# Attention phase: output staging tiles move into the carved buffer, and a two-slot tile with sync-queue DMAs fills OT_all

A Trainium2 kernel in raw Bass, reviewed for correctness before it was run.

## The reference

~~~python
import numpy as np
import jax
import jax.numpy as jnp
def _softmax(x, axis=-1):
    return jax.nn.softmax(x, axis=axis)
def _gelu(x):
    return jax.nn.gelu(x, approximate=True)
def _silu(x):
    return jax.nn.silu(x)
def _sigmoid(x):
    return jax.nn.sigmoid(x)
def _layernorm(x, axis=-1, eps=1e-05):
    m = jnp.mean(x, axis=axis, keepdims=True)
    v = jnp.var(x, axis=axis, keepdims=True)
    return (x - m) / jnp.sqrt(v + eps)
def _scatter_add(tgt, idx, src, axis=0):
    return tgt.at[idx].add(src)
def _segment_sum(src, seg, n):
    return jax.ops.segment_sum(src, seg, n)
kernel_name = 'mk_prb_d2_jaxref_r8_787103'
def setup_inputs(seed: int=0):
    np.random.seed(seed)
    _w = jnp.asarray
    def _L0_attn_setup():
        import jax, jax.numpy as jnp
        import numpy as np
        import math
        B, S, D, H = (4, 256, 128, 16)
        HD = D // H
        key = jax.random.key(seed)
        ks = jax.random.split(key, 9)
        scale = 1.0 / math.sqrt(D)
        inputs = jax.random.normal(ks[0], (B, S, D), dtype=jnp.float32)
        W_q = jax.random.uniform(ks[1], (H, D, HD), minval=-scale, maxval=scale)
        b_q = jax.random.uniform(ks[2], (H, HD), minval=-scale, maxval=scale)
        W_k = jax.random.uniform(ks[3], (H, D, HD), minval=-scale, maxval=scale)
        b_k = jax.random.uniform(ks[4], (H, HD), minval=-scale, maxval=scale)
        W_v = jax.random.uniform(ks[5], (H, D, HD), minval=-scale, maxval=scale)
        b_v = jax.random.uniform(ks[6], (H, HD), minval=-scale, maxval=scale)
        W_o = jax.random.uniform(ks[7], (D, D), minval=-scale, maxval=scale)
        b_o = jax.random.uniform(ks[8], (D,), minval=-scale, maxval=scale)
        return {'inputs': inputs, 'W_q': W_q, 'b_q': b_q, 'W_k': W_k, 'b_k': b_k, 'W_v': W_v, 'b_v': b_v, 'W_o': W_o, 'b_o': b_o}
    _L0_attn_in = _L0_attn_setup()
    def _L0_ffn_setup():
        import jax, jax.numpy as jnp
        import numpy as np
        from jax import lax
        T, B, I, M, O = (32, 64, 128, 128, 128)
        def _xavier(key, shape):
            fan_out, fan_in = shape
            limit = float(np.sqrt(6.0 / (fan_in + fan_out)))
            return jax.random.uniform(key, shape, jnp.float32, -limit, limit)
        key = jax.random.key(seed)
        ks = jax.random.split(key, 9)
        x = jax.random.normal(ks[0], (T, B, I), jnp.float32)
        return {'x': x, 'wf': _xavier(ks[1], (M, I)), 'uf': _xavier(ks[2], (M, M)), 'bf': jnp.zeros((M,), jnp.float32), 'wi': _xavier(ks[3], (M, I)), 'ui': _xavier(ks[4], (M, M)), 'bi': jnp.zeros((M,), jnp.float32), 'wc': _xavier(ks[5], (M, I)), 'uc': _xavier(ks[6], (M, M)), 'bc': jnp.zeros((M,), jnp.float32), 'wo': _xavier(ks[7], (O, I)), 'uo': _xavier(ks[8], (O, M)), 'bo': jnp.zeros((O,), jnp.float32), 'in_c': jnp.zeros((M,), jnp.float32)}
    _L0_ffn_in = _L0_ffn_setup()
    def _L1_attn_setup():
        import jax, jax.numpy as jnp
        import numpy as np
        EMBED_DIM = 128
        NUM_HEADS = 16
        HEAD_DIM = EMBED_DIM // NUM_HEADS
        MAX_REL = 16
        key = jax.random.key(seed)
        ks = jax.random.split(key, 7)
        T, B, E = (128, 4, EMBED_DIM)
        scale = 1.0 / np.sqrt(E)
        return {'query': jax.random.normal(ks[0], (T, B, E), jnp.float32), 'in_proj_weight': jax.random.normal(ks[1], (3 * E, E), jnp.float32) * scale, 'in_proj_bias': jnp.zeros((3 * E,), jnp.float32), 'rel_k_table': jax.random.uniform(ks[2], (2 * MAX_REL + 1, HEAD_DIM), jnp.float32), 'rel_v_table': jax.random.uniform(ks[3], (2 * MAX_REL + 1, HEAD_DIM), jnp.float32), 'out_w': jax.random.normal(ks[4], (E, E), jnp.float32) * scale, 'out_b': jnp.zeros((E,), jnp.float32)}
    _L1_attn_in = _L1_attn_setup()
    def _L1_ffn_setup():
        import jax, jax.numpy as jnp
        import numpy as np
        S, B, H, I, E = (64, 2, 128, 352, 8)
        key = jax.random.key(seed)
        ks = jax.random.split(key, 5)
        return {'hidden_states': jax.random.normal(ks[0], (S, B, H), dtype=jnp.float32), 'router_w': jax.random.normal(ks[1], (E, H), dtype=jnp.float32) * 0.02, 'gate_w': jax.random.normal(ks[2], (E, I, H), dtype=jnp.float32) * 0.02, 'up_w': jax.random.normal(ks[3], (E, I, H), dtype=jnp.float32) * 0.02, 'down_w': jax.random.normal(ks[4], (E, H, I), dtype=jnp.float32) * 0.02}
    _L1_ffn_in = _L1_ffn_setup()
    _d = {'L0_attn_inputs': _L0_attn_in['inputs'], 'L0_attn_W_q': _L0_attn_in['W_q'], 'L0_attn_b_q': _L0_attn_in['b_q'], 'L0_attn_W_k': _L0_attn_in['W_k'], 'L0_attn_b_k': _L0_attn_in['b_k'], 'L0_attn_W_v': _L0_attn_in['W_v'], 'L0_attn_b_v': _L0_attn_in['b_v'], 'L0_attn_W_o': _L0_attn_in['W_o'], 'L0_attn_b_o': _L0_attn_in['b_o'], 'L0_ffn_wf': _L0_ffn_in['wf'], 'L0_ffn_uf': _L0_ffn_in['uf'], 'L0_ffn_bf': _L0_ffn_in['bf'], 'L0_ffn_wi': _L0_ffn_in['wi'], 'L0_ffn_ui': _L0_ffn_in['ui'], 'L0_ffn_bi': _L0_ffn_in['bi'], 'L0_ffn_wc': _L0_ffn_in['wc'], 'L0_ffn_uc': _L0_ffn_in['uc'], 'L0_ffn_bc': _L0_ffn_in['bc'], 'L0_ffn_wo': _L0_ffn_in['wo'], 'L0_ffn_uo': _L0_ffn_in['uo'], 'L0_ffn_bo': _L0_ffn_in['bo'], 'L0_ffn_in_c': _L0_ffn_in['in_c'], 'L1_attn_in_proj_weight': _L1_attn_in['in_proj_weight'], 'L1_attn_in_proj_bias': _L1_attn_in['in_proj_bias'], 'L1_attn_rel_k_table': _L1_attn_in['rel_k_table'], 'L1_attn_rel_v_table': _L1_attn_in['rel_v_table'], 'L1_attn_out_w': _L1_attn_in['out_w'], 'L1_attn_out_b': _L1_attn_in['out_b'], 'L1_ffn_router_w': _L1_ffn_in['router_w'], 'L1_ffn_gate_w': _L1_ffn_in['gate_w'], 'L1_ffn_up_w': _L1_ffn_in['up_w'], 'L1_ffn_down_w': _L1_ffn_in['down_w']}
    _x0 = _d['L0_attn_inputs']
    _d['L0_attn_inputs'] = jax.random.normal(jax.random.fold_in(jax.random.key(seed), 1), (16, 512, 128), dtype=_x0.dtype)
    del _x0
    return _d
def reference(L0_attn_inputs, L0_attn_W_q, L0_attn_b_q, L0_attn_W_k, L0_attn_b_k, L0_attn_W_v, L0_attn_b_v, L0_attn_W_o, L0_attn_b_o, L0_ffn_wf, L0_ffn_uf, L0_ffn_bf, L0_ffn_wi, L0_ffn_ui, L0_ffn_bi, L0_ffn_wc, L0_ffn_uc, L0_ffn_bc, L0_ffn_wo, L0_ffn_uo, L0_ffn_bo, L0_ffn_in_c, L1_attn_in_proj_weight, L1_attn_in_proj_bias, L1_attn_rel_k_table, L1_attn_rel_v_table, L1_attn_out_w, L1_attn_out_b, L1_ffn_router_w, L1_ffn_gate_w, L1_ffn_up_w, L1_ffn_down_w):
    def _L0_attn_ref(inputs, W_q, b_q, W_k, b_k, W_v, b_v, W_o, b_o):
        import jax, jax.numpy as jnp
        import numpy as np
        import math
        B, S, D, H = (4, 256, 128, 16)
        HD = D // H
        seq_len = inputs.shape[1]
        head_dim = W_q.shape[-1]
        q = jnp.einsum('bsd,hde->bhse', inputs, W_q) + b_q[None, :, None, :]
        k = jnp.einsum('bsd,hde->bhse', inputs, W_k) + b_k[None, :, None, :]
        v = jnp.einsum('bsd,hde->bhse', inputs, W_v) + b_v[None, :, None, :]
        scores = jnp.einsum('bhse,bhte->bhst', q, k) / math.sqrt(head_dim)
        causal = jnp.tril(jnp.ones((seq_len, seq_len), dtype=bool))
        scores = jnp.where(causal[None, None], scores, -jnp.inf)
        attn = jax.nn.softmax(scores, axis=-1)
        wv = jnp.einsum('bhst,bhte->bshe', attn, v).reshape(inputs.shape[0], seq_len, -1)
        return wv @ W_o.T + b_o
    def _L0_ffn_ref(x, wf, uf, bf, wi, ui, bi, wc, uc, bc, wo, uo, bo, in_c):
        import jax, jax.numpy as jnp
        import numpy as np
        from jax import lax
        T, B, I, M, O = (32, 64, 128, 128, 128)
        def _xavier(key, shape):
            fan_out, fan_in = shape
            limit = float(np.sqrt(6.0 / (fan_in + fan_out)))
            return jax.random.uniform(key, shape, jnp.float32, -limit, limit)
        batch = x.shape[1]
        c0 = jnp.broadcast_to(in_c, (batch, in_c.shape[0]))
        def step(c, xt):
            ft = jax.nn.sigmoid(xt @ wf.T + c @ uf.T + bf)
            it = jax.nn.sigmoid(xt @ wi.T + c @ ui.T + bi)
            gt = jnp.tanh(xt @ wc.T + c @ uc.T + bc)
            c = ft * c + it * gt
            return (c, None)
        c_final, _ = lax.scan(step, c0, x)
        h = jnp.tanh(jnp.einsum('tbi,oi->tbo', x, wo) + c_final @ uo.T + bo)
        return h
    def _L1_attn_ref(query, in_proj_weight, in_proj_bias, rel_k_table, rel_v_table, out_w, out_b):
        import jax, jax.numpy as jnp
        import numpy as np
        EMBED_DIM = 128
        NUM_HEADS = 16
        HEAD_DIM = EMBED_DIM // NUM_HEADS
        MAX_REL = 16
        T, B, E = query.shape
        H, d = (NUM_HEADS, HEAD_DIM)
        scaling = d ** (-0.5)
        qkv = jnp.einsum('tbe,fe->tbf', query, in_proj_weight) + in_proj_bias
        q, k, v = jnp.split(qkv, 3, axis=-1)
        q = q * scaling
        def to_heads(x):
            return x.reshape(T, B * H, d).transpose(1, 0, 2)
        q, k, v = (to_heads(q), to_heads(k), to_heads(v))
        pos = jnp.arange(T)
        dist = pos[None, :] - pos[:, None]
        idx = jnp.clip(dist, -MAX_REL, MAX_REL) + MAX_REL
        rel_k = rel_k_table[idx]
        rel_v = rel_v_table[idx]
        scores = jnp.einsum('nqd,nkd->nqk', q, k) + jnp.einsum('nqd,qkd->nqk', q, rel_k)
        probs = jax.nn.softmax(scores, axis=-1)
        attn = jnp.einsum('nqk,nkd->nqd', probs, v) + jnp.einsum('nqk,qkd->nqd', probs, rel_v)
        attn = attn.transpose(1, 0, 2).reshape(T, B, E)
        out = jnp.einsum('tbe,fe->tbf', attn, out_w) + out_b
        return out
    def _L1_ffn_ref(hidden_states, router_w, gate_w, up_w, down_w):
        import jax, jax.numpy as jnp
        import numpy as np
        S, B, H, I, E = (64, 2, 128, 352, 8)
        router_logits = jnp.einsum('sbh,eh->sbe', hidden_states, router_w)
        routing_indices = jnp.argmax(router_logits, axis=-1)
        out = jnp.zeros_like(hidden_states)
        for e in range(E):
            mask = (routing_indices == e)[..., None]
            xe = jnp.where(mask, hidden_states, 0.0)
            g = jnp.einsum('sbh,ih->sbi', xe, gate_w[e])
            u = jnp.einsum('sbh,ih->sbi', xe, up_w[e])
            ye = jnp.einsum('sbi,hi->sbh', jax.nn.silu(g) * u, down_w[e])
            out = out + jnp.where(mask, ye, 0.0)
        return out
    x = L0_attn_inputs
    xn = _layernorm(x, axis=-1)
    x = x + _L0_attn_ref(xn, L0_attn_W_q, L0_attn_b_q, L0_attn_W_k, L0_attn_b_k, L0_attn_W_v, L0_attn_b_v, L0_attn_W_o, L0_attn_b_o) + _L0_ffn_ref(xn, L0_ffn_wf, L0_ffn_uf, L0_ffn_bf, L0_ffn_wi, L0_ffn_ui, L0_ffn_bi, L0_ffn_wc, L0_ffn_uc, L0_ffn_bc, L0_ffn_wo, L0_ffn_uo, L0_ffn_bo, L0_ffn_in_c)
    xn = _layernorm(x, axis=-1)
    x = x + _L1_attn_ref(xn, L1_attn_in_proj_weight, L1_attn_in_proj_bias, L1_attn_rel_k_table, L1_attn_rel_v_table, L1_attn_out_w, L1_attn_out_b) + _L1_ffn_ref(xn, L1_ffn_router_w, L1_ffn_gate_w, L1_ffn_up_w, L1_ffn_down_w)
    return x
_drawn_inputs = setup_inputs
def setup_inputs(seed=0):
    import zlib
    import numpy as np
    out = dict(_drawn_inputs(seed))
    spreads = {'L0_ffn_bf': (0.0, 0.592),
     'L0_ffn_bi': (0.0, 0.594),
     'L0_ffn_bc': (0.0, 0.1),
     'L0_ffn_bo': (0.0, 0.1),
     'L0_ffn_in_c': (0.0, 0.8),
     'L1_attn_in_proj_bias': (0.0, 0.502),
     'L1_attn_out_b': (0.0, 0.533)}
    factors = {'L0_attn_W_q': 4.587,
     'L0_attn_b_q': 8.0,
     'L0_attn_W_k': 4.567,
     'L0_attn_b_k': 64.0,
     'L1_ffn_router_w': 8.0,
     'L1_ffn_gate_w': 7.911,
     'L1_ffn_up_w': 7.859,
     'L1_ffn_down_w': 7.86,
     'L1_attn_rel_k_table': 3.753,
     'L1_attn_rel_v_table': 3.549}
    for name, (base, spread) in spreads.items():
        noise = np.random.default_rng([zlib.crc32(name.encode()), seed]).standard_normal(out[name].shape)
        drawn = base * np.exp(spread * noise) if base else spread * noise
        out[name] = jnp.asarray(drawn.astype(out[name].dtype))
    for name, factor in factors.items():
        out[name] = (out[name] * factor).astype(out[name].dtype)
    return out
~~~

## The kernel before

This version passed the check below.

Parts that the change does not touch are left out, as marked.

~~~python
import math
from contextlib import ExitStack
import numpy as np
import concourse.bass as bass
from concourse import mybir
F32 = mybir.dt.float32
BF16 = mybir.dt.bfloat16
F16 = mybir.dt.float16
I32 = mybir.dt.int32
ALU = mybir.AluOpType
ACT = mybir.ActivationFunctionType
AX = mybir.AxisListType
P = 128
B = 16
S = 512
D = 128
NST = S // P
NH = 16
HD = D // NH
HG = 4
NG = NH // HG
GW = HG * HD
NREL = 33
MAXREL = 16
NE = 8
FI = 352
FC = [128, 128, 96]
NTILE = B * NST
NBLK = NTILE + NE
EPS = 1e-5
SCALE = float(HD) ** -0.5
NEG = -1.0e30
BS = 8
NBT = P // BS
NPAIR = NH // 2
GW1 = 2 * HD
NG1 = NST * NPAIR
CHUNKS = [[(3, 0)], [(2, 0), (0, 3 * P)], [(1, 0)]]
GU = 2 * len(CHUNKS)
BU = NG * GU
NU = 2 * BU
LAG_T = 2
LAG_M = 3
LAG_S = 12
LAG_V = 16
LAG_O = 17
LAG_NORM = 18
NQ = S // 32
RING = 4
PRING = 6
NROW = 6 * HD
Q_PARTS, K_PARTS = (0, 0, 0, 1, 1, 2), (0, 1, 2, 0, 1, 0)
GAIN = 10 * math.log(2)
NB = 2 * NG + 2
# ... lines 55 to 57 left out
APART = []
def linker(eng, signal):
    state = {"base": 0, "n": 0}
    def link(ins, apart=False):
        state["n"] += 1
        ins.then_inc(signal, 1)
# ... lines 64 to 79 left out
def program(nc, a, out):
    with ExitStack() as ctx:
        def sem(name):
            return ctx.enter_context(nc.semaphore(name))
        def sb(where, name, shape, dt=F32):
            return where.enter_context(nc.sbuf_tensor(name, shape, dt))
        def ps(where, name, shape, dt=F32):
            return where.enter_context(nc.psum_tensor(name, shape, dt))
        APART[:] = [sem("apart")]
        q_stack = nc.dram_tensor("q_stack", [B, 2, 6, HD * NPAIR, S], BF16, kind="Internal").ap()
        k_stack = nc.dram_tensor("k_stack", [B, 2, 6, HD * NPAIR, S], BF16, kind="Internal").ap()
        v_stack = nc.dram_tensor("v_stack", [B, P, NH * NST * GW], BF16, kind="Internal").ap()
        q1_parts = nc.dram_tensor("q1_parts", [NST, 3, D, NBT * P], BF16, kind="Internal").ap()
        k1_parts = nc.dram_tensor("k1_parts", [NST, 3, D, NBT * P], BF16, kind="Internal").ap()
        r1_parts = nc.dram_tensor("r1_parts", [NST, 3, 2, P, NBT * P], BF16, kind="Internal").ap()
        sorted_x = nc.dram_tensor("sorted_x", [NBLK * P, D], F32, kind="Internal").ap()
        sorted_y = nc.dram_tensor("sorted_y", [NBLK * P, D], F32, kind="Internal").ap()
        ident = sb(ctx, "ident", [P, P])
        X = sb(ctx, "X", [P, B, NST, D])
        HX = sb(ctx, "HX", [P, B, NST, D])
        BIG = sb(ctx, "BIG", [P, 3, B * S])
# ... lines 101 to 105 left out
        LOG = sb(ctx, "LOG", [P, NTILE, NE])
        pos = sb(ctx, "pos", [P, NTILE], I32)
        eb = sb(ctx, "eb", [1, NBLK], I32)
        attn_space = ExitStack()
        OT_all = sb(attn_space, "OT_all", [P, B, S])
        WC = sb(attn_space, "WC", [P, D])
        carved = [0]
        o_carved = [0]
        def carve(shape, dt=F32, of_o=False):
            n = int(np.prod(shape[1:])) * (1 if dt == F32 else 2) // (1 if dt == F32 else 4)
            used = o_carved if of_o else carved
            at = used[0]
            used[0] += n
            if of_o:
                assert used[0] <= B * S
                v = OT_all[:, :, :].rearrange("p b s -> p (b s)")[:, at:at + n]
            else:
                assert used[0] <= 3 * B * S
# ... lines 124 to 128 left out
        QS, KS = carve([P, 2, NPAIR, S], BF16), carve([P, 2, NPAIR, S], BF16)
        VG = carve([P, 2, NG, NST, HG, GW], BF16)
        EM = carve([P, 4, P], BF16)
        after_stacks = carved[0]
        pa = ExitStack()
        WN = ("wq", "wk", "wv", "wf", "wi", "wc", "wo", "uf", "ui", "uc", "uo")
        W_all = carve([P, len(WN), D])
        W = {n: W_all[:, i, :] for i, n in enumerate(WN)}
# ... lines 137 to 140 left out
        XN, XNT = carve([P, 2, 4, D]), carve([P, 2, S])
        QK = carve([P, 2, 2, S])
        RES = carve([P, 2, S])
        PARTS = carve([P, 2, 2, 3, S], BF16, of_o=True)
        VS = carve([P, 2, NG, NST, HG, GW], BF16, of_o=True)
# ... lines 146 to 148 left out
        TG, CA = carve([P, 3, S]), carve([P, 2, S])
        NZ = 4
# ... lines 151 to 170 left out
        NWA = 5
        def two_steps(eng, body):
            with eng.Fori(0, B // 2 - 1) as i:
                body(i * 2, 0, False)
                body(i * 2 + 1, 1, False)
            body(B - 2, 0, False)
            body(B - 1, 1, True)
        def v_part(s, t):
# ... lines 179 to 181 left out
        def b_tiles(t, b):
            return t[:, bass.ds(b, 1)].rearrange("p a n d -> p (a n) d")
        def load_stacks(sp, n, s):
            for stack, tile in ((q_stack, QS), (k_stack, KS)):
                for ab in range(2):
                    rows = stack[bass.ds(n, 1), ab].rearrange("a r (d h) s -> (a r d) (h s)", d=HD)
                    sp.dma_start(tile[64 * ab:64 * ab + NROW, s].rearrange("p h s -> p (h s)"), rows)\
                      .then_inc(stack_in[s], 16)
        def load_values(sp, n, s):
            sp.dma_start(VG[:, s].rearrange("p g k h x -> p (g k h x)"),
                         v_stack[bass.ds(n, 1)].rearrange("a p x -> (a p) x")).then_inc(stack_in[s], 16)
        with nc.Block() as block:
            @block.sync
            def _(sp):
                def load_x(b, s):
                    sp.dma_start(b_tiles(X, b), a["x"][bass.ds(b, 1)].rearrange("a (n p) d -> p (a n) d", p=P))\
                      .then_inc(x_in[s], 16)
                load_x(0, 0)
# ... lines 200 to 205 left out
                for half in range(2):
                    for n, (src, r0) in enumerate((("ident", 0), ("ident", 64), ("mask", 0), ("mask", 64))):
                        sp.dma_start(EMf[64 * half:64 * half + 64, n, :], a[src][r0:r0 + 64, :]).then_inc(const_in, 16)
                def body(b, s, last):
                    if not isinstance(b, int):
                        wait_apart(sp, x_in[s], b * 8 + (16 - 8 * s))
                        load_x(b + 2, s)
                    for n, (stack, order) in enumerate(((q_stack, Q_PARTS), (k_stack, K_PARTS))):
                        sp.wait_ge(parts_ready, b * 2 + (n + 5))
                        for ab in range(2):
                            part = PARTS[64 * ab:64 * ab + 64, s, n]
                            for r0, r1 in ((0, 3), (3, 5), (5, 6)):
                                t0 = order[r0]
                                src = part[:, t0:t0 + (r1 - r0)] if n else part[:, t0:t0 + 1].to_broadcast([64, r1 - r0, S])
                                sp.dma_start(stack[bass.ds(b, 1), ab, r0:r1].rearrange("a r x s -> x (a r) s"), src)\
                                  .then_inc(parts_stored[s], 16)
                    sp.wait_ge(v2_ready, b + 2)
                    sp.dma_start(v_stack[bass.ds(b, 1)].rearrange("a p x -> (a p) x"),
                                 VS[:, s].rearrange("p g k h x -> p (g k h x)")).then_inc(parts_stored[s], 16)
                with sp.Fori(0, B // 2 - 1) as i:
                    body(i * 2, 0, False)
                    body(i * 2 + 1, 1, False)
                sp.wait_ge(parts_stored[0], 208 + 208)
                sp.wait_ge(stack_clear, 1)
                load_stacks(sp, 0, 0)
                load_values(sp, 0, 0)
                body(B - 2, 0, False)
                body(B - 1, 1, True)
                for s in range(2):
                    sp.wait_ge(parts_stored[s], 208 + 208 * (B // 2))
            @block.scalar
            def _(act):
# ... lines 238 to 259 left out
                transposed(0, 0)
                def body(b, s, last):
                    act.wait_ge(parts_stored[s], b * 104 + (208 - 104 * s))
                    for n in range(2):
# ... lines 264 to 268 left out
                        nc.scalar.activation(PARTS[:, s, n, 0, :], psQ[:, n, :], ACT.Identity, **args).then_inc(qk_sb, 1)
                    if not last:
                        transposed(b + 1, 1 - s)
                    act.wait_ge(v_out, b + 2)
# ... lines 273 to 284 left out
                act.wait_ge(vs_clear, 2)
                two_steps(act, body)
                act.wait_ge(zero_out, 16 * NZ)
            @block.vector
            def _(dve):
# ... lines 290 to 302 left out
                nc.vector.memset(KS, 1.0).then_inc(stack_clear, 1)
                first, per = count(), 3
                def body(b, s, last):
                    at(b * per + first)
                    if not last:
                        norm(b + 1, 1 - s)
                    dve.wait_ge(v_ps, b + 1)
# ... lines 310 to 320 left out
                    dve.wait_ge(c_ready, b + 2)
                    assert last or count() == per
                two_steps(dve, body)
            @block.gpsimd
            def _(pool):
# ... lines 326 to 338 left out
                nc.gpsimd.tensor_copy(EM, EMf).then_inc(em_ready, 1)
                def body(b, s, last):
                    for n in range(2):
                        pool.wait_ge(qk_sb, b * 2 + (n + 3))
                        pool.wait_ge(parts_ready, b * 2 + (n + 3))
                        nc.gpsimd.tensor_tensor(RES[:, n, :], QK[:, s, n, :], PARTS[:, s, n, 0, :], ALU.subtract)\
                            .then_inc(a_pool, 1)
                        if n == 0 and not last:
                            power(pool, b + 1)
                    pool.wait_ge(v0_ready, b + 1)
# ... lines 349 to 355 left out
                    nc.gpsimd.tensor_tensor(v_part(s, 2), v_natural(VR), v_part(s, 1), ALU.subtract).then_inc(v2_ready, 1)
                two_steps(pool, body)
            @block.tensor
            def _(pe):
# ... lines 360 to 362 left out
                def transposes(n, s):
                    pe.wait_ge(xn_ready, n + 1)
                    pe.wait_ge(xnT_ready, n)
                    for t in range(4):
                        ins = nc.tensor.transpose(psT[:, t * P:(t + 1) * P], XN[:, s, t, :], ident[:, :])
                    ins.then_inc(xnT_ps, 1)
                transposes(0, 0)
                def body(b, s, last):
                    pe.wait_ge(xnT_ready, b + 1)
                    xT = XNT[:, s, :]
                    pe.wait_ge(qk_sb, b * 2 + 2)
                    nc.tensor.matmul(psQ[:, 0, :], WQK[:, 0, :], xT, start=True, stop=True).then_inc(q_ps, 1)
                    nc.tensor.matmul(psQ[:, 1, :], WQK[:, 1, :], xT, start=True, stop=True).then_inc(k_ps, 1)
                    pe.wait_ge(v_out, b + 1)
                    for t in range(4):
                        ins = nc.tensor.matmul(psV[:, t, :], xT[:, t * P:(t + 1) * P], W["wv"], start=True, stop=True)
                    ins.then_inc(v_ps, 1)
                    pe.wait_ge(h_out, b + 1)
                    for t in range(4):
                        ins = nc.tensor.matmul(psH[:, t, :], xT[:, t * P:(t + 1) * P], W["wo"], start=True, stop=True)
                    ins.then_inc(h_ps, 1)
                    pe.wait_ge(gates_ready, b + 1)
                    for n, w in enumerate(("wf", "wi", "wc")):
                        nc.tensor.matmul(psG[:, n, :], W[w], xT, start=True, stop=False)
                    if not last:
                        transposes(b + 1, 1 - s)
                    pe.wait_ge(c_ready, b + 1)
                    for n in range(3):
                        ins = nc.tensor.matmul(psG[:, n, :], U2[:, n, :], C2[:, :], start=False, stop=True)
                    ins.then_inc(g_ps, 1)
                two_steps(pe, body)
        pa.close()
        pb = ExitStack()
        carved[0] = after_stacks
        PR = carve([P, RING, 2, S])
        P1, P2 = carve([P, PRING, 2, S], F16), carve([P, PRING, 2, S], F16)
        OB = sb(pb, "OB", [P, NQ, GW])
        OU, RI = sb(pb, "OU", [P, NQ, NG, HD]), sb(pb, "RI", [P, NQ, NG])
        ON = sb(pb, "ON", [P, S])
        NM = sb(pb, "NM", [P, 2, HG * NST])
        NP = sb(pb, "NP", [HG * NST, 2, P], BF16)
        psS = ps(pb, "psS", [P, 3, S])
        psST = ps(pb, "psST", [P, 3, S])
        psO = ps(pb, "psO", [P, S])
        psN = ps(pb, "psN", [P, S])[0:HG * NST, 0:P]
        max_in = [sem(f"max_in{g}") for g in range(NG)]
        s_done, max_done, nt_done, n_split = (sem(n) for n in ("s_done", "max_done", "nt_done", "n_split"))
        st_done, exp_done, p1_done, p2_done, pv_done = (sem(n) for n in (
            "st_done", "exp_done", "p1_done", "p2_done", "pv_done"))
        o_evac, b_dve, wc_in = sem("o_evac"), sem("b_dve"), sem("wc_in")
        def where(v):
            v = v % NU
            return v // BU, v // GU % NG, v % GU // 2, v % 2
        def keys_of(c):
            return ([(0, 0, 0, S)], [(1, P, 0, 3 * P), (3, 3 * P, 3 * P, S)], [(2, 2 * P, 0, 2 * P)])[c]
        def width(c):
            return 2 * P if c == 2 else S
        def rows(ab, n):
            return slice(64 * ab, 64 * ab + n)
        def skewed(eng, body):
            for u in range(NU):
                body(0, u, lambda lag, u=u: u - lag >= 0)
            with eng.Fori(1, B // 2) as i:
                for u in range(NU):
                    body(i, u, lambda lag: True)
            for u in range(LAG_NORM + 1):
                body(B // 2, u, lambda lag, u=u: u - lag < 0 and lag > 0)
        def group(i, v):
            return i * (2 * NG) + v // GU
        with nc.Block() as block:
            @block.sync
            def _(sp):
                def put_maxima(n, s, g):
                    sp.wait_ge(n_split, n * (2 * NG) + (2 * g + 2))
                    for ab in range(2):
                        for t in range(2):
                            row = 64 * ab + NROW + t
                            sp.dma_start(QS[row:row + 1, s, 2 * g:2 * g + 2].rearrange("p h (q s) -> p (h q) s", q=NST),
                                         NP[8 * ab:8 * ab + 8, t, :]).then_inc(max_in[g], 16)
                def batch(n, s, last):
                    put_maxima(n, s, 0)
                    put_maxima(n, s, 1)
                    if not last:
                        wait_apart(sp, exp_done, n * (2 * BU) + 3)
                        load_stacks(sp, n + 1, 1 - s)
                        wait_apart(sp, pv_done, n * (BU // 2) + 3)
                        load_values(sp, n + 1, 1 - s)
                    put_maxima(n, s, 2)
                    put_maxima(n, s, 3)
                for h in range(HG):
                    for g in range(NG):
                        at, row = h * GW + g * HD, (g * HG + h) * HD
                        sp.dma_start(WC[at:at + HD, :], a["attn_wo"][row:row + HD, :]).then_inc(wc_in, 16)
                two_steps(sp, batch)
                sp.wait_ge(wc_in, 16 * NH)
            @block.gpsimd
            def _(pool):
                with pool.Fori(0, B) as n:
                    for v in range(BU):
                        _, _, c, _ = where(v)
                        w = width(c)
                        pool.wait_ge(p1_done, n * BU + (v + 1))
                        nc.gpsimd.tensor_tensor(P2[:, v % PRING, :, 0:w], PR[:, v % RING, :, 0:w], P1[:, v % PRING, :, 0:w],
                                                ALU.subtract).then_inc(p2_done, 1)
            @block.tensor
            def _(pe):
                pe.wait_ge(em_ready, 1)
                def body(i, u, has):
                    if has(0):
                        s, g, c, hp = where(u)
                        if u % BU == 0:
                            pe.wait_ge(stack_in[s], i * 80 + 80)
                        pe.wait_ge(max_done, i * (2 * NU) + (2 * u + 2))
                        for qb, c0 in CHUNKS[c]:
                            c1 = c0 + (qb + 1) * P
                            for ab in range(2):
                                r = rows(ab, NROW)
                                nc.tensor.matmul(psS[:, (2 * u + ab) % 3, c0:c1],
                                                 QS[r, s, 2 * g + hp, qb * P:(qb + 1) * P],
                                                 KS[r, s, 2 * g + hp, 0:(qb + 1) * P], start=True, stop=False)
                            for ab in range(2):
                                r = rows(ab, 64)
                                nc.tensor.matmul(psS[:, (2 * u + ab) % 3, c1 - P:c1], EM[r, 0, :], EM[r, 2, :],
                                                 start=False, stop=False)
                            for ab in range(2):
                                r = rows(ab, 64)
                                ins = nc.tensor.matmul(psS[:, (2 * u + ab) % 3, c1 - 64:c1], EM[r, 1, :], EM[r, 3, 64:P],
                                                       start=False, stop=True)
                        ins.then_inc(s_done, 1)
                    if has(LAG_T) and (u - LAG_T) % GU == GU - 1:
                        v = u - LAG_T
                        pe.wait_ge(max_done, i * (2 * NU) + (2 * v + 5))
# ... lines 495 to 497 left out
                    if has(LAG_S):
                        v = u - LAG_S
                        s, g, c, hp = where(v)
                        if v % GU == 0:
                            pe.wait_ge(max_in[g], (i * 2 + v // BU) * 64 + 64)
                        pe.wait_ge(exp_done, i * (2 * NU) + (2 * v + 2))
                        for kb, q0, c0, c1 in keys_of(c):
                            for ab in range(2):
                                r = rows(ab, NROW + 2)
                                nc.tensor.matmul(psST[:, (2 * v + ab) % 3, c0:c1],
                                                 KS[r, s, 2 * g + hp, kb * P:(kb + 1) * P],
                                                 QS[r, s, 2 * g + hp, q0:S], start=True, stop=False)
                            for half in range(2):
                                for ab in range(2):
                                    r = rows(ab, 64)
                                    ins = nc.tensor.matmul(psST[:, (2 * v + ab) % 3, c0 + 64 * half:c0 + 64 * half + 64],
                                                           EM[r, 2 + half, :], EM[r, 0, 0:64], start=False, stop=(half == 1))
                        ins.then_inc(st_done, 1)
                    if has(LAG_V) and (u - LAG_V) % 2 == 1:
                        v = u - LAG_V
                        s, g, c, _ = where(v)
                        if c == 0:
                            pe.wait_ge(o_evac, group(i, v) + 1)
                        pe.wait_ge(p2_done, i * NU + (v + 1))
                        for kb, q0, c0, c1 in keys_of(c):
                            for n, part in enumerate((P1, P2)):
                                for h in range(HG):
                                    ins = nc.tensor.matmul(psO[GW * h:GW * (h + 1), q0:S], VG[:, s, g, kb, h, :],
                                                           part[:, (v - 1 + h // 2) % PRING, h % 2, c0:c1],
                                                           start=(c == 0 and n == 0), stop=(c == 2 and n == 1))
# ... lines 528 to 530 left out
            def _(act):
                act.sem_inc(exp_done, 3)
                act.sem_inc(pv_done, 3)
                act.sem_inc(o_evac, 1)
                def body(i, u, has):
                    if has(LAG_S):
# ... lines 537 to 547 left out
                        _, _, c, _ = where(v)
                        w = width(c)
                        act.wait_ge(exp_done, i * (2 * NU) + (2 * v + 5))
                        act.wait_ge(pv_done, i * (NU // 2) + (v // 2 + 1))
                        nc.scalar.copy(P1[:, v % PRING, :, 0:w], PR[:, v % RING, :, 0:w]).then_inc(p1_done, 1)
                skewed(act, body)
            @block.vector
            def _(dve):
                dve.sem_inc(max_done, 3)
                def body(i, u, has):
                    if has(0):
                        _, g, c, hp = where(u)
                        dve.wait_ge(s_done, i * NU + (u + 1))
                        for ab in range(2):
                            for qb, c0 in CHUNKS[c]:
                                n = 8 * ab + 4 * hp + qb
                                ins = nc.vector.tensor_reduce(NM[:, g % 2, n:n + 1],
                                                              psS[:, (2 * u + ab) % 3, c0:c0 + (qb + 1) * P], AX.X, ALU.max,
                                                              negate=True)
                            ins.then_inc(max_done, 1)
                    if has(LAG_M) and (u - LAG_M) % GU == GU - 1:
                        v = u - LAG_M
                        j, (_, g, _, _) = group(i, v), where(v)
                        dve.wait_ge(nt_done, j + 1)
                        if has(LAG_M + GU):
                            dve.wait_ge(max_in[(g - 1) % NG], (i * 2 + v // BU) * 64 + (64 if g else 0))
                        nc.vector.tensor_scalar(NP[:, 0, :], psN, GAIN, None, ALU.add).then_inc(n_split, 1)
                        dve.wait_ge(n_split, j * 2 + 1)
                        nc.vector.scalar_tensor_tensor(NP[:, 1, :], psN, GAIN, NP[:, 0, :],
                                                       ALU.add, ALU.subtract).then_inc(n_split, 1)
                    if has(LAG_O) and (u - LAG_O) % GU == GU - 1:
                        v = u - LAG_O
                        n, (_, g, _, _) = i * 2 + v // BU, where(v)
                        dve.wait_ge(pv_done, i * (NU // 2) + (v // 2 + 4))
                        if has(LAG_O + GU):
                            dve.wait_ge(b_dve, n * NB + 2 * g)
                        nc.vector.transpose(OB[:, :, :].rearrange("p q r -> p (q r)"), psO[:, :]).then_inc(o_evac, 1)
                    if has(LAG_NORM) and (u - LAG_NORM) % GU == GU - 1:
                        v = u - LAG_NORM
                        n, (_, g, _, _) = i * 2 + v // BU, where(v)
                        dve.wait_ge(o_evac, group(i, v) + 2)
                        nc.vector.tensor_reduce(OU[:, :, g, :], OB[:, :, 0:3 * HD].rearrange("p q (t e) -> p q e t", t=3),
                                                AX.X, ALU.add).then_inc(b_dve, 1)
                        nc.vector.reciprocal(RI[:, :, g:g + 1], OB[:, :, 3 * HD:3 * HD + 1]).then_inc(b_dve, 1)
                        if g == NG - 1:
                            dve.wait_ge(b_dve, n * NB + 2 * NG)
                            nc.vector.tensor_tensor(ON[:, :].rearrange("p (n e) -> p n e", e=HD),
                                                    OU[:, :, :, :].rearrange("p q g e -> p (q g) e"),
                                                    RI[:, :, :].rearrange("p q g -> p (q g)").unsqueeze(2)
                                                    .to_broadcast([P, NQ * NG, HD]), ALU.mult).then_inc(b_dve, 1)
                            dve.wait_ge(b_dve, n * NB + (2 * NG + 1))
                            nc.vector.transpose(OT_all[:, bass.ds(n, 1)].rearrange("p a s -> p (a s)"), ON[:, :])\
                              .then_inc(b_dve, 1)
                skewed(dve, body)
        pb.close()
        pc = ExitStack()
        XB1 = BIG[:, 0, :].rearrange("p (k t s) -> p k t s", t=B, s=BS)
        rw = sb(pc, "rw", [P, NE])
        ab_row = sb(pc, "ab_row", [P, D])
        CU = C2[:, :].rearrange("p (n d) -> p n d", n=NST)
        carved[0] = B * S
        HS, XS, XT = carve([P, 2, 4, D]), carve([P, 2, 4, D]), carve([P, 2, S])
        c_in, cu_ps = sem("c_in"), sem("cu_ps")
        y_ps, x1_ready, hs_pre, hs_ready, xs_ready, xT_ps, xT_sb = (sem(n) for n in (
            "y_ps", "x1_ready", "hs_pre", "hs_ready", "xs_ready", "xT_ps", "xT_sb"))
        r_ps, log_sb, xs_copied, c_dve, c_pool = (sem(n) for n in ("r_ps", "log_sb", "xs_copied", "c_dve", "c_pool"))
        xb1_ready = sem("xb1_ready")
        psA2 = ps(pc, "psA2", [P, 4, D])
        psB = ps(pc, "psB", [P, 2, 4, D])
        psR = ps(pc, "psR", [P, S])[:, 0:4 * NE]
        psCU = ps(pc, "psCU", [P, NST, D])
        def flat(t):
            return t.rearrange("p t d -> p (t d)")
        with nc.Block() as block:
            @block.sync
            def _(sp):
                sp.dma_start(rw[:, :], a["router"]).then_inc(c_in, 16)
                sp.dma_start(ab_row[:, :], a["attn_bo"].to_broadcast([P, D])).then_inc(c_in, 16)
            @block.gpsimd
            def _(pool):
                pool.sem_inc(xs_copied, 2)
                pool.wait_ge(c_in, 32)
                def add_bias(n):
                    nc.gpsimd.tensor_tensor(b_tiles(X, n), b_tiles(X, n),
                                            ab_row[:, :].unsqueeze(1).to_broadcast([P, NST, D]), ALU.add).then_inc(c_pool, 1)
                add_bias(0)
                def body(b, s, last):
                    if not last:
                        add_bias(b + 1)
                    power(pool, b + B)
                    wait_apart(pool, xs_ready, b + 1)
                    nc.gpsimd.tensor_copy(b_tiles(HX, b), XS[:, s]).then_inc(xs_copied, 1)
                two_steps(pool, body)
            @block.tensor
            def _(pe):
# ... lines 643 to 649 left out
                def output(n, s):
                    pe.wait_ge(x1_ready, n + 1)
                    for t in range(4):
                        ins = nc.tensor.matmul(psB[:, s, t, :], OT_all[:, n, t * P:(t + 1) * P], WC[:, :],
                                               start=True, stop=True)
                    ins.then_inc(y_ps, 1)
                output(0, 0)
                def body(b, s, last):
                    if not last:
                        output(b + 1, 1 - s)
                    pe.wait_ge(xs_ready, b + 1)
# ... lines 661 to 673 left out
            def _(act):
# ... lines 675 to 680 left out
                output(0, 0)
                def body(b, s, last):
                    if not last:
                        output(b + 1, 1 - s)
                    act.wait_ge(xT_ps, b + 3)
# ... lines 686 to 688 left out
                    act.wait_ge(xT_sb, b + 2)
                    nc.scalar.copy(XB1[:, :, bass.ds(b, 1), :].rearrange("p k a s -> p k (a s)"),
                                   XT[:, s, :].rearrange("p (k s) -> p k s", s=BS)).then_inc(xb1_ready, 1)
                    act.wait_ge(r_ps, b + 3)
                    nc.scalar.copy(LOG[:, bass.ds(b * NST, NST), :].rearrange("p n e -> p (n e)"), psR).then_inc(log_sb, 1)
                two_steps(act, body)
            @block.vector
            def _(dve):
# ... lines 697 to 705 left out
                per = 4
                def body(b, s, last):
                    at(b * per + 1)
                    if not last:
                        tanh_argument(b + 1, 1 - s)
                    dve.wait_ge(c_pool, b + 1)
# ... lines 712 to 721 left out
                    assert count() == per
                two_steps(dve, body)
        pc.close()
        attn_space.close()
# ... lines 726 to 730 left out
        OH, ET = rsb([P, NTILE, NE]), rsb([P, NTILE, NE])
        TOT, INC = rsb([P, NE, NTILE]), rsb([P, NE, NTILE])
# ... lines 733 to 739 left out
        VT = BIG[:, 2, :].rearrange("p (j x) -> p j x", j=NG1)
        carved[0], limit = B * S, 2 * B * S
        XTS, Q32 = carve([P, 2, 4, P]), carve([P, NBT, P])
        REST = carve([P, 4, S])
        QKP = carve([P, 4, 3, S], BF16)
        WP = rsb([P, 3, D])
# ... lines 746 to 748 left out
        RP = rsb([P, 2, 3, NBT, B, BS], BF16)
# ... lines 750 to 754 left out
        NIT = 20
        SPLIT = [j for j in range(NIT) if not 8 <= j < 12]
        NSP = len(SPLIT)
        psRank, psTot = (psRT[:, n, :].rearrange("p (j e) -> p j e", e=NE) for n in range(2))
        e_const, e_oh, e_rank, pos_ready, scattered, e_dve = (sem(n) for n in (
            "e_const", "e_oh", "e_rank", "pos_ready", "scattered", "e_dve"))
        with nc.Block() as block:
            @block.sync
            def _(sp):
# ... lines 764 to 775 left out
                sp.sem_inc(rel_out, 96)
                with sp.Fori(0, NST) as st:
                    for n, parts in enumerate((q1_parts, k1_parts)):
                        for c in range(4):
                            k = n * 4 + c
                            sp.wait_ge(third_done, st * NSP + (k + 5))
                            sp.dma_start(parts[bass.ds(st, 1), :, :, c * S:(c + 1) * S].rearrange("a t p s -> p (a t) s"),
                                         QKP[:, k % 4]).then_inc(qk_out[k % 4], 16)
                    for half in range(2):
                        sp.wait_ge(third_done, st * NSP + (8 + 4 * half + 8))
                        for t in range(3):
                            sp.dma_start(r1_parts[bass.ds(st, 1), t, half].rearrange("a p s -> (a p) s"),
                                         RP[:, half, t].rearrange("p k t s -> p (k t s)")).then_inc(rel_out, 16)
                for s in range(4):
# ... lines 790 to 792 left out
            def _(act):
                act.wait_ge(p_in, 80)
                nc.scalar.mul(bq1[:, 2:3], bq1[:, 0:1], SCALE).then_inc(p_act, 1)
                act.wait_ge(p_act, 1)
                with act.Fori(0, NST) as st:
                    def second(k):
                        act.wait_ge(rest_done, st * NSP + (k + 5))
# ... lines 800 to 807 left out
                    def v_operand(c):
                        nc.scalar.copy(XTS[:, c % 2], XB1[:, bass.ds(st * NBT + 4 * c, 4)].rearrange("p k t s -> p k (t s)"))\
                          .then_inc(p_act, 1)
                    v_operand(0)
# ... lines 812 to 842 left out
            def _(dve):
# ... lines 844 to 879 left out
                dve.wait_ge(p_in, 80)
                with dve.Fori(0, NST) as st:
                    def third(k):
                        dve.wait_ge(second_done, st * NSP + (k + 1))
# ... lines 884 to 891 left out
                    for k, j in enumerate(SPLIT):
# ... lines 893 to 907 left out
                        if j == 7:
                            for c in range(4):
                                dve.wait_ge(p_ps, st * NIT + (9 + c))
                                for n in range(4):
                                    ins = nc.vector.tensor_tensor(
                                        VT[:, bass.ds(st * NPAIR, NPAIR), (4 * c + n) * GW1:(4 * c + n + 1) * GW1],
                                        psC[:, c, n * P:(n + 1) * P].rearrange("p (g x) -> p g x", g=NPAIR),
                                        bv1.rearrange("p (g x) -> p g x", g=NPAIR), ALU.add)
# ... lines 916 to 919 left out
            def _(pe):
# ... lines 921 to 925 left out
                pe.wait_ge(p_in, 80)
                with pe.Fori(0, NST) as st:
                    for j in range(NIT):
                        if j < 4:
# ... lines 930 to 1005 left out
        L_T, L_S, L_V, L_E, L_F, L_N = 2, 16, 20, 22, 31, 37
        MROW = 104
# ... lines 1008 to 1019 left out
        with nc.Block() as block:
# ... lines 1021 to 1170 left out
            def _(act):
# ... lines 1172 to 1192 left out
                token_major(0, 0)
                def step(b, s, last):
                    if not last:
                        token_major(b + 1, 1 - s)
# ... lines 1197 to 1289 left out
        GUW = carve([P, NE, 2 * FI])
        DW = carve([P, NE, len(FC), D])
        GUWf, DWf = GUW.rearrange("p e f -> p (e f)"), DW.rearrange("p e c d -> p (e c d)")
        XB, XBT = carve([P, 4, P]), carve([P, 2, P])
        TH, HH = carve([P, 2, FI]), carve([P, 2, FI])
        HT, YB = carve([P, 2, 3 * P]), carve([P, 4, D])
# ... lines 1296 to 1315 left out
        with nc.Block() as block:
            @block.sync
            def _(sp):
# ... lines 1319 to 1325 left out
                def load(n, s):
                    sp.wait_ge(xb_ps, n + 1)
                    sp.dma_start(XB[:, s, :], sorted_x[bass.ds(n * P, P), :]).then_inc(xb_in[s], 16)
                def store(n, s):
                    sp.wait_ge(y2_sb, n + 3)
                    sp.dma_start(sorted_y[bass.ds(n * P, P), :], YB[:, s, :]).then_inc(y2_out[s], 16)
                for n in range(8):
                    load(n, n % 4)
# ... lines 1334 to 1427 left out
            def _(pool):
                for s in range(4):
                    pool.wait_ge(y2_out[s], 16 * (NBLK // 4 + 1))
                for b in range(B):
                    for st in range(NST):
                        j = b * NST + st
                        pool.indirect_dma_start(HX[:, b, st, :], None, sorted_y,
                                                bass.IndirectOffsetOnAxis(pos[:, j:j + 1], 0)).then_inc(gathered[b // 2], 16)
        pe_.close()
def kernel(**inputs):
# ... lines 1438 to 1463 left out
    arrays = {
# ... lines 1465 to 1475 left out
        "relk": _np.tile(_np.repeat(v["L1_attn_rel_k_table"].T, 2, axis=0), (NPAIR, 1)),
# ... lines 1477 to 1495 left out
    for k, x in arrays.items():
        aps[k] = nc.dram_tensor(f"in_{k}", x.shape, _mybir.dt.from_np(x.dtype), kind="ExternalInput").ap()
    out = nc.dram_tensor("out", (B, S, D), F32, kind="ExternalOutput").ap()
# ... lines 1499 to 1502 left out
~~~

## The change

The normalisation tiles `OB` and `ON` leave their own SBUF allocations and are carved from the unused tail of `BIG`, which frees SBUF. The vector engine no longer transposes straight into a dynamic slice of `OT_all`. It writes one of two fixed slots of `OTB`, and the sync engine copies that slot to `OT_all[:, n]` one batch later through `keep`. `b_dve` tells sync that a slot is full, and `ot_in` tells vector that a slot may be overwritten.

~~~diff
--- before.py
+++ after.py
@@ -395,11 +395,10 @@
         pb = ExitStack()
         carved[0] = after_stacks
         PR = carve([P, RING, 2, S])
         P1, P2 = carve([P, PRING, 2, S], F16), carve([P, PRING, 2, S], F16)
-        OB = sb(pb, "OB", [P, NQ, GW])
+        OB, ON, OTB = carve([P, NQ, GW]), carve([P, S]), carve([P, 2, S])
         OU, RI = sb(pb, "OU", [P, NQ, NG, HD]), sb(pb, "RI", [P, NQ, NG])
-        ON = sb(pb, "ON", [P, S])
         NM = sb(pb, "NM", [P, 2, HG * NST])
         NP = sb(pb, "NP", [HG * NST, 2, P], BF16)
         psS = ps(pb, "psS", [P, 3, S])
         psST = ps(pb, "psST", [P, 3, S])
@@ -408,9 +407,9 @@
         max_in = [sem(f"max_in{g}") for g in range(NG)]
         s_done, max_done, nt_done, n_split = (sem(n) for n in ("s_done", "max_done", "nt_done", "n_split"))
         st_done, exp_done, p1_done, p2_done, pv_done = (sem(n) for n in (
             "st_done", "exp_done", "p1_done", "p2_done", "pv_done"))
-        o_evac, b_dve, wc_in = sem("o_evac"), sem("b_dve"), sem("wc_in")
+        o_evac, b_dve, wc_in, ot_in = sem("o_evac"), sem("b_dve"), sem("wc_in"), sem("ot_in")
         def where(v):
             v = v % NU
             return v // BU, v // GU % NG, v % GU // 2, v % 2
         def keys_of(c):
@@ -438,24 +437,35 @@
                         for t in range(2):
                             row = 64 * ab + NROW + t
                             sp.dma_start(QS[row:row + 1, s, 2 * g:2 * g + 2].rearrange("p h (q s) -> p (h q) s", q=NST),
                                          NP[8 * ab:8 * ab + 8, t, :]).then_inc(max_in[g], 16)
-                def batch(n, s, last):
+                def keep(n, s):
+                    wait_apart(sp, b_dve, n * NB + NB)
+                    sp.dma_start(OT_all[:, bass.ds(n, 1)].rearrange("p a s -> p (a s)"), OTB[:, s, :]).then_inc(ot_in, 16)
+                def batch(n, s, first, last):
                     put_maxima(n, s, 0)
                     put_maxima(n, s, 1)
                     if not last:
                         wait_apart(sp, exp_done, n * (2 * BU) + 3)
                         load_stacks(sp, n + 1, 1 - s)
                         wait_apart(sp, pv_done, n * (BU // 2) + 3)
                         load_values(sp, n + 1, 1 - s)
+                    if not first:
+                        keep(n - 1, 1 - s)
                     put_maxima(n, s, 2)
                     put_maxima(n, s, 3)
                 for h in range(HG):
                     for g in range(NG):
                         at, row = h * GW + g * HD, (g * HG + h) * HD
                         sp.dma_start(WC[at:at + HD, :], a["attn_wo"][row:row + HD, :]).then_inc(wc_in, 16)
-                two_steps(sp, batch)
+                batch(0, 0, True, False)
+                with sp.Fori(0, B // 2 - 1) as i:
+                    batch(i * 2 + 1, 1, False, False)
+                    batch(i * 2 + 2, 0, False, False)
+                batch(B - 1, 1, False, True)
+                keep(B - 1, 1)
                 sp.wait_ge(wc_in, 16 * NH)
+                sp.wait_ge(ot_in, 16 * B)
             @block.gpsimd
             def _(pool):
                 with pool.Fori(0, B) as n:
                     for v in range(BU):
@@ -580,9 +590,9 @@
                         n, (_, g, _, _) = i * 2 + v // BU, where(v)
                         dve.wait_ge(pv_done, i * (NU // 2) + (v // 2 + 4))
                         if has(LAG_O + GU):
                             dve.wait_ge(b_dve, n * NB + 2 * g)
-                        nc.vector.transpose(OB[:, :, :].rearrange("p q r -> p (q r)"), psO[:, :]).then_inc(o_evac, 1)
+                        nc.vector.transpose(OB.rearrange("p q r -> p (q r)"), psO[:, :]).then_inc(o_evac, 1)
                     if has(LAG_NORM) and (u - LAG_NORM) % GU == GU - 1:
                         v = u - LAG_NORM
                         n, (_, g, _, _) = i * 2 + v // BU, where(v)
                         dve.wait_ge(o_evac, group(i, v) + 2)
@@ -590,15 +600,16 @@
                                                 AX.X, ALU.add).then_inc(b_dve, 1)
                         nc.vector.reciprocal(RI[:, :, g:g + 1], OB[:, :, 3 * HD:3 * HD + 1]).then_inc(b_dve, 1)
                         if g == NG - 1:
                             dve.wait_ge(b_dve, n * NB + 2 * NG)
-                            nc.vector.tensor_tensor(ON[:, :].rearrange("p (n e) -> p n e", e=HD),
+                            nc.vector.tensor_tensor(ON.rearrange("p (n e) -> p n e", e=HD),
                                                     OU[:, :, :, :].rearrange("p q g e -> p (q g) e"),
                                                     RI[:, :, :].rearrange("p q g -> p (q g)").unsqueeze(2)
                                                     .to_broadcast([P, NQ * NG, HD]), ALU.mult).then_inc(b_dve, 1)
                             dve.wait_ge(b_dve, n * NB + (2 * NG + 1))
-                            nc.vector.transpose(OT_all[:, bass.ds(n, 1)].rearrange("p a s -> p (a s)"), ON[:, :])\
-                              .then_inc(b_dve, 1)
+                            if has(LAG_NORM + 2 * BU):
+                                dve.wait_ge(ot_in, n * 16 - 16)
+                            nc.vector.transpose(OTB[:, v // BU % 2, :], ON).then_inc(b_dve, 1)
                 skewed(dve, body)
         pb.close()
         pc = ExitStack()
         XB1 = BIG[:, 0, :].rearrange("p (k t s) -> p k t s", t=B, s=BS)
~~~

## The check

The check is the build for the chip, then a run in the instruction-level simulator with its race detector on. The run must end, and the outputs must be finite and agree with the reference within bounds. The ways it can end:

A. it passes
B. a data race: two accesses to the same memory (SBUF, PSUM or DRAM) that nothing orders, a PSUM bank conflict among them
C. a semaphore race: a wait that different increments can meet, or an increment or clear that is not ordered with a wait and can change what the wait sees
D. deadlock or hang: instructions wait on each other for ever, whether the build finds the cycle, the simulator stops, or the run times out
E. NaN or inf turns up in an output or on the way
F. wrong values: finite, but they differ from the reference by more than the check allows
G. a read of memory that was never written or still holds another tile's data, or an access out of bounds
H. the build refuses the kernel: no space, an operand or instruction that the hardware rules do not allow, or a check of the builder such as low-precision accumulation
I. the chip stops the program with an error

## The review, before the run

**Space.** `QS` and `KS` take 4096 words each, `VG` 2048 and `EM` 256, so `after_stacks` is 10496. `PR` adds 4096, `P1` and `P2` 3072 each, giving 20736. `OB`, `ON` and `OTB` add 512 + 512 + 1024, giving 22784 of the 24576 allowed. The pieces are disjoint. The phase A tiles at those addresses belong to an earlier Block.

**Slots and indices.** Vector writes `OTB[:, v // BU % 2, :]`. At u=41, v=23 gives slot 0 and n=2i. At u=17, v=-1 gives slot 1 and n=2i-1. `keep(n - 1, 1 - s)` reads slot 0 for even batches and slot 1 for odd ones. All 16 batches are copied, the last by `keep(B - 1, 1)`. Every slot is fully written before it is read.

**Full signal.** Each batch adds 4·2 + 2 = 10 increments to `b_dve`, all from vector. `wait_apart(sp, b_dve, n * NB + NB)` is therefore met exactly by batch n's last transpose. Later increments come from the same in-order engine, so this wait is safe.

**Deadlock.** In batch n, sync waits for batch n-1's normalisation, which vector issues 17 units into batch n. `put_maxima(n, s, 2)`, delayed behind it, needs the split at unit 20, and PE needs its result at unit 24. Nothing up to unit 17 depends on that store, so there is no cycle.

**End of phase.** `sp.wait_ge(ot_in, 16 * B)` asks for the complete total of 256 before `OT_all` is read by the next Block. This is safe.

**Ordering inside vector.** The existing `b_dve` waits still cover `OB`, `OU`, `RI` and `ON`. Moving their storage changes no dependence. The arithmetic is unchanged.

**Free signal, the least trusted place.** Before overwriting a slot in batch n, vector executes `dve.wait_ge(ot_in, n * 16 - 16)`. The count intends "copies 0 to n-2 have finished", and as arithmetic that is right. But every copy, of either slot, increments the one semaphore `ot_in`.

Take n=2: the wait is for 16, meaning copy 0, which reads slot 0. Sync issues `keep(1, 1)` in batch 2, as soon as batch 1's transpose has raised `b_dve` to 20, and ahead of `put_maxima(2, 0, 2)`. Vector's split for batch 2, group 3 waits for `max_in[2]`. So `keep(1, 1)` has certainly been issued before vector reaches the wait.

Nothing has waited on `ot_in` for copy 0 by then. Vector's batch 1 transpose asked only for `ot_in` ≥ 0, and sync never looks at `ot_in` until the end. Copies 0 and 1 can be in flight together when `keep(1, 1)` is issued. The same overlap is possible for every n from 2 to 15, with copies n-2 and n-1.

The Trainium skill's DMA page says that completion is not FIFO per issuing engine. It also says that two in-flight DMAs sharing a semaphore can satisfy a wait meant for the first; it asks for one semaphore per in-flight slot. Sharing the sync queue therefore does not by itself order the increments of two copies.

In time, the copies are about a batch apart and 256 KB each, so the stored values would probably be right. A detector that judges by ordering does not rely on that.

The surrounding code follows the stricter rule: `stack_in[s]`, `parts_stored[s]`, `qk_out[k % 4]` and `max_in[g]` are split by slot or group. `load_x` waits on its own `x_in[s]` before it adds to it again, although `X` has a separate place for every batch. That wait makes sense only if two outstanding loads on one semaphore are unacceptable.

**Smaller doubts.** `carve` is called with a two-dimensional shape for `ON`, and part of its body is not shown. `n - 1` on a loop expression should build.

Chances: A 15%, B 5%, C 73%, D 2%, E 0.5%, F 1%, G 0.5%, H 2.5%, I 0.5%.

Forecast: C

## The result

The version failed with a semaphore race.

~~~text
SemaphoreRace: DVE (I-5572) waits for semaphore $155 ot_in >= 224, which can be met by SP (I-1099) (incremented it to 224) and also by SP (I-1128) (incremented it to 240): on hardware the wait may pass after either.
~~~

## The repair

A later version passed the same check. Against the failing version:

~~~diff
--- before.py
+++ after.py
@@ -402,19 +402,20 @@
         NP = sb(pb, "NP", [HG * NST, 2, P], BF16)
         psS = ps(pb, "psS", [P, 3, S])
         psST = ps(pb, "psST", [P, 3, S])
         psO = ps(pb, "psO", [P, S])
         psN = ps(pb, "psN", [P, S])[0:HG * NST, 0:P]
         max_in = [sem(f"max_in{g}") for g in range(NG)]
         s_done, max_done, nt_done, n_split = (sem(n) for n in ("s_done", "max_done", "nt_done", "n_split"))
         st_done, exp_done, p1_done, p2_done, pv_done = (sem(n) for n in (
             "st_done", "exp_done", "p1_done", "p2_done", "pv_done"))
-        o_evac, b_dve, wc_in, ot_in = sem("o_evac"), sem("b_dve"), sem("wc_in"), sem("ot_in")
+        o_evac, b_dve, wc_in = sem("o_evac"), sem("b_dve"), sem("wc_in")
+        ot_in = [sem("ot_in0"), sem("ot_in1")]
         def where(v):
             v = v % NU
             return v // BU, v // GU % NG, v % GU // 2, v % 2
         def keys_of(c):
             return ([(0, 0, 0, S)], [(1, P, 0, 3 * P), (3, 3 * P, 3 * P, S)], [(2, 2 * P, 0, 2 * P)])[c]
         def width(c):
             return 2 * P if c == 2 else S
         def rows(ab, n):
             return slice(64 * ab, 64 * ab + n)
@@ -434,19 +435,19 @@
                 def put_maxima(n, s, g):
                     sp.wait_ge(n_split, n * (2 * NG) + (2 * g + 2))
                     for ab in range(2):
                         for t in range(2):
                             row = 64 * ab + NROW + t
                             sp.dma_start(QS[row:row + 1, s, 2 * g:2 * g + 2].rearrange("p h (q s) -> p (h q) s", q=NST),
                                          NP[8 * ab:8 * ab + 8, t, :]).then_inc(max_in[g], 16)
                 def keep(n, s):
                     wait_apart(sp, b_dve, n * NB + NB)
-                    sp.dma_start(OT_all[:, bass.ds(n, 1)].rearrange("p a s -> p (a s)"), OTB[:, s, :]).then_inc(ot_in, 16)
+                    sp.dma_start(OT_all[:, bass.ds(n, 1)].rearrange("p a s -> p (a s)"), OTB[:, s, :]).then_inc(ot_in[s], 16)
                 def batch(n, s, first, last):
                     put_maxima(n, s, 0)
                     put_maxima(n, s, 1)
                     if not last:
                         wait_apart(sp, exp_done, n * (2 * BU) + 3)
                         load_stacks(sp, n + 1, 1 - s)
                         wait_apart(sp, pv_done, n * (BU // 2) + 3)
                         load_values(sp, n + 1, 1 - s)
                     if not first:
@@ -458,19 +459,20 @@
                         at, row = h * GW + g * HD, (g * HG + h) * HD
                         sp.dma_start(WC[at:at + HD, :], a["attn_wo"][row:row + HD, :]).then_inc(wc_in, 16)
                 batch(0, 0, True, False)
                 with sp.Fori(0, B // 2 - 1) as i:
                     batch(i * 2 + 1, 1, False, False)
                     batch(i * 2 + 2, 0, False, False)
                 batch(B - 1, 1, False, True)
                 keep(B - 1, 1)
                 sp.wait_ge(wc_in, 16 * NH)
-                sp.wait_ge(ot_in, 16 * B)
+                for s in range(2):
+                    sp.wait_ge(ot_in[s], 16 * (B // 2))
             @block.gpsimd
             def _(pool):
                 with pool.Fori(0, B) as n:
                     for v in range(BU):
                         _, _, c, _ = where(v)
                         w = width(c)
                         pool.wait_ge(p1_done, n * BU + (v + 1))
                         nc.gpsimd.tensor_tensor(P2[:, v % PRING, :, 0:w], PR[:, v % RING, :, 0:w], P1[:, v % PRING, :, 0:w],
                                                 ALU.subtract).then_inc(p2_done, 1)
@@ -601,19 +603,19 @@
                         nc.vector.reciprocal(RI[:, :, g:g + 1], OB[:, :, 3 * HD:3 * HD + 1]).then_inc(b_dve, 1)
                         if g == NG - 1:
                             dve.wait_ge(b_dve, n * NB + 2 * NG)
                             nc.vector.tensor_tensor(ON.rearrange("p (n e) -> p n e", e=HD),
                                                     OU[:, :, :, :].rearrange("p q g e -> p (q g) e"),
                                                     RI[:, :, :].rearrange("p q g -> p (q g)").unsqueeze(2)
                                                     .to_broadcast([P, NQ * NG, HD]), ALU.mult).then_inc(b_dve, 1)
                             dve.wait_ge(b_dve, n * NB + (2 * NG + 1))
                             if has(LAG_NORM + 2 * BU):
-                                dve.wait_ge(ot_in, n * 16 - 16)
+                                dve.wait_ge(ot_in[v // BU % 2], (i + v // NU) * 16)
                             nc.vector.transpose(OTB[:, v // BU % 2, :], ON).then_inc(b_dve, 1)
                 skewed(dve, body)
         pb.close()
         pc = ExitStack()
         XB1 = BIG[:, 0, :].rearrange("p (k t s) -> p k t s", t=B, s=BS)
         rw = sb(pc, "rw", [P, NE])
         ab_row = sb(pc, "ab_row", [P, D])
         CU = C2[:, :].rearrange("p (n d) -> p n d", n=NST)
         carved[0] = B * S
~~~

## Why

**The lines.** `keep` ends every copy, of either `OTB` slot, with `.then_inc(ot_in, 16)`. Before vector overwrites a slot it executes `dve.wait_ge(ot_in, n * 16 - 16)`. That count means "copies 0 to n-2 have finished", but it cannot tell which copies supplied the increments.

**The message in numbers.** The wait for 224 is n = 15, because 15·16 − 16 = 224. It lies in the closing pass of `skewed`, where i = `B // 2` = 8. At u = 17, v = −1, so n = 16 − 1 = 15 and the slot is 1. The copy that must be finished is copy 13, the previous reader of slot 1.

Counted in issue order, copy 13 is the fourteenth and takes `ot_in` to 224. Sync issues it in the loop's last trip, i = 6, inside `batch(i * 2 + 2, 0, False, False)`. Copy 14 reads slot 0, is issued from `batch(B - 1, 1, False, True)`, and takes the count to 240. These match the two increments in the message.

**Why both can meet the wait.**
1. Sync issues copy 14 once `b_dve` reaches 150, vector's transpose for batch 14. Before that transpose vector waited only for `ot_in` ≥ 208, meaning copies 0 to 12. Nothing has waited for copy 13.
2. After `keep(14, 0)`, sync goes on to `put_maxima(15, 1, 2)`. At u = 2 of the closing pass, vector's split for group 3 of batch 15 waits for `max_in[2]` ≥ 1024, which needs those stores. So copy 14 has been issued before vector reaches u = 17.
3. Copies 13 and 14 may therefore both be outstanding at the wait. The 16 increments above 208 may come from either.

**The repair.** `ot_in = [sem("ot_in0"), sem("ot_in1")]` and `.then_inc(ot_in[s], 16)` give each slot its own count. The wait becomes `dve.wait_ge(ot_in[v // BU % 2], (i + v // NU) * 16)`.

- At u = 41, v = 23, the value is 16·i. Before batch 2i, slot 0 has had exactly i copies.
- At u = 17, v = −1, the value is 16·(i − 1). Before batch 2i − 1, slot 1 has had exactly i − 1 copies.
- For n = 15 that is 112 on `ot_in[1]`, from copies 1, 3, …, 13.

The next increment of that semaphore belongs to copy 15. `keep` issues copy 15 only after `b_dve` reaches 160, which is the transpose following this very wait. No other copy can supply the count, so this is a cure and not a silencing of the check.

The closing loop `sp.wait_ge(ot_in[s], 16 * (B // 2))` only follows from the split. The old closing wait for 256 asked for the total and was sound. Removing `ot_in` from the tuple line is bookkeeping.

The carved `OB`, `ON` and `OTB`, the unrolled first and last batches and the position of `keep` are unchanged in the passing version, so none of them is enough by itself to cause this failure.

**Not settled.** By the same counting two copies can be in flight together from n = 2 on when the later one is issued, yet the message names n = 15. The output does not show why that wait was the one reported. No run shows a wrong value.

## On a chip

It could do harm: the Trainium skill's DMA page says that two in-flight DMAs on one semaphore can satisfy a wait before the first has fully landed, so vector could overwrite slot 1 while copy 13 still reads it, and part of batch 13 in `OT_all` would hold batch 15's values. By the code the two copies are issued about a batch apart, so some DMA engines would have to lag far behind others. No chip run is shown.

## The review in hindsight

The forecast was right, and the cause it named is the one the tool reported. The deciding step was asking who had waited for the older copy when the newer one was issued, and finding "Vector's batch 1 transpose asked only for `ot_in` ≥ 0, and sync never looks at `ot_in` until the end." It also used `max_in[2]` to show that the newer copy is already issued when vector waits. The remedy it cited, one semaphore per in-flight slot, is what the repair does.

It worked the case n = 2 and extended it to "every n from 2 to 15". The tool names n = 15, which is inside that range, but the review did not count out the closing pass of `skewed`, where that wait lies.

One argument is weaker than it sounds. The review says the `x_in[s]` wait before `load_x` "makes sense only if two outstanding loads on one semaphore are unacceptable"; the code does not show the reason for that wait.

## What to carry to other kernels

When a direct write is replaced by a staging tile with several slots and a DMA, give each slot its own completion semaphore. A running total over all slots can be arithmetically right and still be met by the wrong copy. For every wait on a DMA semaphore, list the DMAs that may already have been issued on it by then. If their increments add up to more than the awaited value and nothing had waited for the intended one when the later ones were issued, the wait alone does not prove that the intended one has finished, even when one engine issued them all.
